# Graph network layers with edge gathers, attention and gated messages

A Trainium2 kernel in raw Bass, and a series of changes to it. Each change is traced through the code, then its result is given.

The kernel keeps 6250 nodes as 49 blocks of 128 in SBUF and walks the sorted edges as 220 groups of four 128-edge tiles. For each group of a summing pass Pool gathers node rows by indirect DMA, VectorE builds one-hot matrices, TensorE transposes them, picks the block's own rows and sums the messages by matmul, ScalarE applies the functions, and VectorE adds the sums into `ACC`. `run_pipeline` gives every stage a lag, unrolls the first and last steps and puts the middle ones in a `Fori` of eight steps. Each stage raises at least one counter of `P`, and the readers and next writers of a slot wait, directly or through another stage, for counts computed from their group and the base that `begin` took. Node-wise work between the passes runs in up to four chained lanes, closed by `barrier()`.

## The inputs

The reference program's inputs, by name, type and shape:

~~~text
x: float32 [6250, 128]
src: int32 [106250]
dst: int32 [106250]
edge_weight: float32 [106250]
L0_gnn_reaction_features: float32 [3125, 128]
L0_gnn_W: float32 [2, 128, 128]
L0_gnn_att: float32 [2, 256]
L0_gnn_bias: float32 [2, 128]
L0_gnn_gamma: float32 [2, 128]
L0_gnn_beta: float32 [2, 128]
L1_gnn_mW1: float32 [256, 128]
L1_gnn_mb1: float32 [128]
L1_gnn_mW2: float32 [128, 128]
L1_gnn_mb2: float32 [128]
L1_gnn_uW1: float32 [256, 128]
L1_gnn_ub1: float32 [128]
L1_gnn_uW2: float32 [128, 128]
L1_gnn_ub2: float32 [128]
L2_gnn_W_src: float32 [128, 128]
L2_gnn_b_src: float32 [128]
L2_gnn_W_dst: float32 [128, 128]
L2_gnn_b_dst: float32 [128]
L2_gnn_W1a: float32 [128, 128]
L2_gnn_W1b: float32 [128, 128]
L2_gnn_b1: float32 [128]
L2_gnn_W2: float32 [128, 128]
L2_gnn_b2: float32 [128]
L2_gnn_W3: float32 [128, 128]
L2_gnn_b3: float32 [128]
L2_gnn_ln_g: float32 [128]
L2_gnn_ln_b: float32 [128]
L2_gnn_Wg1a: float32 [128, 128]
L2_gnn_Wg1b: float32 [128, 128]
L2_gnn_bg1: float32 [128]
L2_gnn_Wg2: float32 [128, 1]
L2_gnn_bg2: float32 [1]
L2_gnn_W_out: float32 [128, 128]
L2_gnn_b_out: float32 [128]
L3_gnn_W1: float32 [128, 128]
L3_gnn_a_src1: float32 [4, 32]
L3_gnn_a_dst1: float32 [4, 32]
L3_gnn_b1: float32 [128]
L3_gnn_W2: float32 [128, 128]
L3_gnn_a_src2: float32 [4, 32]
L3_gnn_a_dst2: float32 [4, 32]
L3_gnn_b2: float32 [128]
~~~

## The kernel

This version passes the check below. Parts that the changes do not touch are left out, as marked.

~~~python
from contextlib import ExitStack
import numpy as np
import concourse.bass as bass
from concourse import mybir
F32 = mybir.dt.float32
I32 = mybir.dt.int32
BF16 = mybir.dt.bfloat16
ALU = mybir.AluOpType
ACT = mybir.ActivationFunctionType
AX = mybir.AxisListType
N = 6250
K = 106250
D = 128
RF = 3125
NB = 49
P0, C0 = 125, 850
TC = 10
NG = 220
NT = 4 * NG
U = 8
BIG = 1e30
TINY = 1e-37
EPS = 1e-5
TW = 132
GROUPS = [(b, min(4, NB - b)) for b in range(0, NB, 4)]
def build(nc, a, out):
    ctx = ExitStack()
    dram = lambda n, s, d=F32: nc.dram_tensor(n, s, d, kind="Internal").ap()
    sb = lambda n, s, d=F32: ctx.enter_context(nc.sbuf_tensor(n, s, d))
    sem = lambda n: ctx.enter_context(nc.semaphore(n))
    with ctx:
# ... lines 32 to 34 left out
        X = sb("X", [128, NB, D])
        H = sb("H", [128, NB, D])
        ACC = sb("ACC", [128, NB, 133])
        B2 = sb("B2", [128, NB * 260])
        REC = sb("REC", [128, 2, NT, 4])
        IDX = sb("IDX", [128, 3, NT], I32)
        MX = sb("MX", [128, NB, 4])
        NV = sb("NV", [128, NB, 12])
        WT = sb("WT", [128, 1400])
        WK = sb("WK", [128, 8800])
        ident = sb("ident", [128, 128])
        iof = sb("iof", [128, 128])
        STG = sb("STG", [128, 4, 4], I32)
        PS = ctx.enter_context(nc.psum_tensor("PS", [128, 8, 512], F32))
        BLK = REC[:, :, :, 3].bitcast(I32)
        ENG = {"pe": nc.tensor, "dve": nc.vector, "act": nc.scalar, "pool": nc.gpsimd, "sp": nc.sync}
        prog = {k: [] for k in ENG}
        class Count:
            def __init__(self, name):
                self.sem, self.at = sem(name), 0
# ... lines 55 to 57 left out
        def barrier():
            bar.at += 5
            goal = bar.at
            for e in ENG:
                def f(eng, goal=goal, e=e, landed=[(c.sem, c.at) for c in chain_d if c.at]):
                    if e == "sp":
                        for s_, v_ in landed:
                            eng.wait_ge(s_, v_)
                    eng.drain().then_inc(bar.sem, 1)
                    eng.wait_ge(bar.sem, goal)
                prog[e].append(f)
        def chains(gens):
            lists = [list(g) for g in gens]
            lanes = [[] for _ in range(min(len(lists), 4))]
            for i, l in enumerate(lists):
                lanes[i % len(lanes)] += l
            for n in range(max(len(l) for l in lanes)):
                for i, l in enumerate(lanes):
                    if n >= len(l):
                        continue
                    e, fn = l[n]
                    cc, cd = chain_c[i], chain_d[i]
                    wc, wd = cc.at, cd.at
                    if e == "sp":
                        k = fn(None)
                        cd.at += 16 * k
                    else:
                        cc.at += 1
                    def f(eng, e=e, fn=fn, cc=cc, cd=cd, wc=wc, wd=wd):
                        if wc:
                            eng.wait_ge(cc.sem, wc)
                        if wd:
                            eng.wait_ge(cd.sem, wd)
                        if e == "sp":
                            fn(lambda o, i_: eng.dma_start(o, i_, allow_slow_non_contiguous=True).then_inc(cd.sem, 16))
                        else:
                            fn(eng).then_inc(cc.sem, 1)
                    prog[e].append(f)
        def dmas(pairs):
            def fn(start):
                if start is not None:
                    for o, i in pairs:
                        start(o, i)
                return len(pairs)
            return ("sp", fn)
        def op(e, name, *args, **kw):
            return (e, lambda eng: call(eng, name)(*args, **kw))
# ... lines 105 to 122 left out
        def many(e, calls):
            def fn(eng):
                for name, args, kw in calls:
                    last = call(eng, name)(*args, **kw)
                return last
            return (e, fn)
        def row(v):
            return v.rearrange("(o d) -> o d", o=1)
        OBV = [X, H, ACC]
        ob_at = []
        o, j = 0, 0
        CH = C0 // TC
# ... lines 135 to 154 left out
        T_ = WK[0:P0, 1000:1490]
        V_ = [WK[0:P0, 1500 + 500 * i:1990 + 500 * i] for i in range(4)]
# ... lines 157 to 163 left out
        IN_ = [WK[0:P0, 4400 + 500 * i:4890 + 500 * i] for i in range(2)]
        LT = WK[0:P0, 5400:5464].bitcast(BF16)
        ON = WK[0:P0, 5500:5564].bitcast(BF16)
# ... lines 167 to 192 left out
        for o in range(2):
# ... lines 194 to 205 left out
            def f(eng):
                for ch in range(CH):
                    eng.tensor_tensor(
                        ob_at[ch].rearrange("p (b t) -> p b t", t=TC),
                        blkf[:, ch * TC:ch * TC + TC].unsqueeze(1).broadcast_to([P0, NB, TC]),
                        iof[0:P0, 0:NB].unsqueeze(2).broadcast_to([P0, NB, TC]),
                        ALU.is_equal).then_inc(c_ob.sem, 1)
            prog["dve"].append(f)
            def f(eng, a_ob=a_ob):
                for ch in range(CH):
                    eng.wait_ge(c_ob.sem, a_ob + ch + 1)
                    mm = eng.matmul(PS[0:P0, 0, 0:490], ON[:, 0:P0], ob_at[ch], start=(ch == 0), stop=(ch == CH - 1))
                mm.then_inc(c_mm.sem, 1)
# ... lines 219 to 234 left out
            def f(eng, a_v=a_v):
                for ch in range(CH):
                    if ch >= 2:
                        eng.wait_ge(c_v.sem, a_v + ch - 1)
                    q = 2 * (ch % 2)
                    eng.matmul(PS[0:P0, q, 0:490], LT[:, 0:P0], ob_at[ch], start=True, stop=True)
                    eng.matmul(PS[0:P0, q + 1, 0:490], ON[:, 0:P0], ob_at[ch], start=True,
                               stop=True).then_inc(c_mm.sem, 1)
            prog["pe"].append(f)
            def f(eng, a_mm=a_mm, a_x=a_x):
                x = a_x
                for ch in range(CH):
# ... lines 247 to 249 left out
                    I_ = IN_[ch % 2]
# ... lines 251 to 280 left out
            def f(eng, o=o, goal=s_sc.at + 16 * C0):
                for t in range(C0):
                    eng.indirect_dma_start(
                        out=recd[o], out_offset=bass.IndirectOffsetOnAxis(ap=posi[:, t:t + 1], axis=0),
                        in_=rec[:, t, :], in_offset=None).then_inc(s_sc.sem, 16)
                eng.wait_ge(s_sc.sem, goal)
            prog["pool"].append(f)
# ... lines 288 to 294 left out
            if o == 1:
                steps.append(op("dve", "tensor_scalar", IDX[:, 2, :], REC[:, 1, :, 1].bitcast(I32),
                                RF - 1, None, ALU.min))
            chains([steps])
            barrier()
        def run_pipeline(stages):
            for e, list_ in stages.items():
                L = max(lag for lag, _ in list_)
                j0 = -(-(L + 8) // U) * U
                j1 = NG // U * U
                def f(eng, list_=list_, L=L, j0=j0, j1=j1):
                    def step(j, u):
                        for lag, fn in list_:
                            if isinstance(j, int) and not 0 <= j - lag < NG:
                                continue
                            fn(eng, j - lag, (u - lag) % U)
                    for j in range(j0):
                        step(j, j % U)
                    with eng.Fori(j0 // U, j1 // U) as i:
                        for u in range(U):
                            step(i * U + u, u)
                    for j in range(j1, NG + L):
                        step(j, j % U)
                prog[e].append(f)
        P = {n: Count("p_" + n) for n in ("ix", "oh", "pt", "ot", "sv", "e", "ex", "r", "ag", "u", "x", "m",
                                          "zt", "h1", "p2", "h2", "p3", "z3", "mv", "th", "rs", "gf")}
        PG_ = [Count(f"p_g{r}") for r in range(4)]
        def blocks(eng, o, g):
            _, v = nc.values_load_multi_w_load_instructions(
                BLK[0:1, o, bass.ds(g * 4, 4)], engines=[eng.engine], min_val=0, max_val=NB - 1,
                skip_runtime_bounds_check_because="node numbers are below 6250, so blocks are below 49")
            return v
        def begin():
            return {n: c.at for n, c in P.items()}, [c.at for c in PG_]
        def end(counts):
            for n, k in counts.items():
                P[n].at += k * NG
            for c in PG_:
                c.at += 64 * (NG // 4)
        def wait(eng, n, at, g, ahead=1, k=1):
            if isinstance(g, int) and g + ahead <= 0:
                return
            eng.wait_ge(P[n].sem, (g + ahead) * k + at[n])
        def gather(idx, table, G, at, atg, last):
            def fn(eng, g, r):
                wait(eng, last, at, g, -3)
                wait(eng, "gf", at, g, 0)
                eng.wait_ge(bar.sem, 5)
                eng.tensor_copy(STG[:, r % 4, :], IDX[:, idx, bass.ds(g * 4, 4)]
                                if not isinstance(g, int) else IDX[:, idx, g * 4:g * 4 + 4]).then_inc(P["gf"].sem, 1)
                wait(eng, "gf", at, g, 1)
                eng.wait_ge(bar.sem, 5)
                for k in range(4):
                    eng.indirect_dma_start(
                        out=G[:, r % 4, k, :], out_offset=None, in_=table,
                        in_offset=bass.IndirectOffsetOnAxis(ap=STG[:, r % 4, k:k + 1], axis=0)
                    ).then_inc(PG_[r % 4].sem, 16)
            return fn
        def gathered(eng, g, r, atg):
            if isinstance(g, int):
                eng.wait_ge(PG_[r % 4].sem, atg[r % 4] + 64 * (g // 4 + 1))
            else:
                eng.wait_ge(PG_[r % 4].sem, (g - r % 4) * 16 + (64 + atg[r % 4]))
        def sl(t, g, n=4):
            return slice(g * n, g * n + n) if isinstance(g, int) else bass.ds(g * n, n)
        def low(o, g):
            return REC[:, o, sl(None, g), 0].unsqueeze(2).broadcast_to([128, 4, 128])
        io4 = iof[:, :].unsqueeze(1).broadcast_to([128, 4, 128])
        def onehot(o, OH, cmp, at, free):
            def fn(eng, g, r):
                wait(eng, free, at, g, -7)
                eng.tensor_tensor(OH[:, r, :, :], io4, low(o, g), cmp).then_inc(P["oh"].sem, 1)
            return fn
        def pe_t(OH, at, bank):
            def fn(eng, g, r):
                wait(eng, "oh", at, g)
                wait(eng, "ot", at, g, -len(bank) + 1)
                for k in range(4):
                    t = eng.transpose(PS[:, bank[r % len(bank)], 128 * k:128 * k + 128], OH[:, r, k, :], ident[:, :])
                t.then_inc(P["pt"].sem, 1)
            return fn
        def act_ot(OT, at, bank):
            def fn(eng, g, r):
                wait(eng, "pt", at, g)
                wait(eng, "sv", at, g, -1)
                eng.activation(OT[:, r % 2, :], PS[:, bank[r % len(bank)], :], ACT.Copy).then_inc(P["ot"].sem, 1)
            return fn
        def pe_sv(o, OT, SELF, W, SV, at, free, nbuf):
            def fn(eng, g, r):
                v = blocks(eng, o, g)
                wait(eng, "ot", at, g)
                wait(eng, free, at, g, -nbuf + 1)
                for k in range(4):
                    mm = eng.matmul(SV(r, k), OT[:, r % 2, 128 * k:128 * k + 128],
                                    SELF[:, bass.ds(v[k] * W, W)], start=True, stop=True)
                mm.then_inc(P["sv"].sem, 1)
            return fn
        def pe_ag(OH, R, W, AG, at, nbuf):
            def fn(eng, g, r):
                wait(eng, "r", at, g)
                wait(eng, "x", at, g, -nbuf + 1, 4)
                for k in range(4):
                    mm = eng.matmul(AG(r, k), OH[:, r, k, :], R[:, r % 2, k, 0:W], start=True, stop=True)
                mm.then_inc(P["ag"].sem, 1)
            return fn
        def dve_u(o, W, AG, at):
            accf = ACC[:, :, :].rearrange("p b d -> p (b d)")
            def fn(eng, g, r):
                v = blocks(eng, o, g)
                wait(eng, "ag", at, g)
                for k in range(4):
                    d = accf[:, bass.ds(v[k] * 133, W)]
                    wait(eng, "x", at, g * 4 + k, 0)
                    eng.tensor_tensor(d, d, AG(r, k), ALU.add).then_inc(P["x"].sem, 1)
            return fn
        wk = [0]
        def work(*shape, dt=F32):
            n = int(np.prod(shape))
            v = WK[:, wk[0]:wk[0] + n]
            wk[0] += n
            assert wk[0] <= 8800, wk[0]
            if len(shape) > 1:
                names = "abcd"[:len(shape)]
                v = v.rearrange("p (" + " ".join(names) + ") -> p " + " ".join(names),
                                **{names[i]: shape[i] for i in range(1, len(shape))})
            return v
        def max_pass(o, Hn):
            wk[0] = 0
            G = work(4, 4, 4)
            OH = work(8, 4, 128)
            XR = work(2, 4 * Hn, 128) if Hn == 1 else work(1, 4 * Hn, 128)
            TM = work(2, 4, Hn)
            nx = 2 if Hn == 1 else 1
            at, atg = begin()
            mxf = MX[:, :, :].rearrange("p b h -> p (b h)")
            def act_x(eng, g, r):
                gathered(eng, g, r, atg)
                wait(eng, "oh", at, g)
                wait(eng, "pt", at, g, -nx + 1)
                for k in range(4):
                    for h in range(Hn):
                        i = eng.activation(XR[:, r % nx, k * Hn + h, :], OH[:, r, k, :], ACT.Identity,
                                           bias=G[:, r % 4, k, h:h + 1], scale=-BIG)
                i.then_inc(P["e"].sem, 1)
            def pe(eng, g, r):
                wait(eng, "e", at, g)
                wait(eng, "m", at, g, -1)
                for k in range(4):
                    for h in range(Hn):
                        q = k * Hn + h
                        bank = (r % 2) * Hn + q // 4
                        t = eng.transpose(PS[:, bank, 128 * (q % 4):128 * (q % 4) + 128], XR[:, r % nx, q, :],
                                          ident[:, :])
                t.then_inc(P["pt"].sem, 1)
            def dve_m(eng, g, r):
                wait(eng, "pt", at, g)
                wait(eng, "x", at, g, -1, 4)
                eng.tensor_reduce(
                    TM[:, r % 2, :, :].rearrange("p k h -> p (k h)"),
                    PS[:, (r % 2) * Hn:(r % 2) * Hn + Hn, :].rearrange("p b (q n) -> p (b q) n", n=128),
                    AX.X, ALU.max).then_inc(P["m"].sem, 1)
            def dve_u2(eng, g, r):
                v = blocks(eng, o, g)
                wait(eng, "m", at, g)
                for k in range(4):
                    d = mxf[:, bass.ds(v[k] * 4, Hn)]
                    wait(eng, "x", at, g * 4 + k, 0)
                    eng.tensor_tensor(d, d, TM[:, r % 2, k, :], ALU.max).then_inc(P["x"].sem, 1)
            run_pipeline({
                "pool": [(0, gather(o, stab, G, at, atg, "e"))],
                "dve": [(4, dve_u2), (3, dve_m), (0, onehot(o, OH, ALU.not_equal, at, "e"))],
                "act": [(1, act_x)],
                "pe": [(2, pe)],
            })
            end({"gf": 1, "oh": 1, "e": 1, "pt": 1, "m": 1, "x": 4})
            barrier()
        def attention_pass(o, idx, kind):
            wk[0] = 0
            Hn = 4 if kind == "gat" else 1
            KS = {"a1": 2, "a2": 1, "gat": 8}[kind]
            WR = {"a1": 130, "a2": 129, "gat": 132}[kind]
            G = work(4, 4, TW)
            OH = work(8, 4, 128)
            OT = work(2, 512)
            R = work(2, 4, 133)
            E = work(2, 4, Hn)
            LR = work(2, 4, Hn)
            DD = work(2, 4, Hn)
            VA = work(2, 4)
            EX = work(4, 4, Hn)
            at, atg = begin()
            SELF = B2[:, 0:NB * KS]
            SV = lambda r, k: PS[:, 2 + r % 2, k * KS:k * KS + KS]
            AG = lambda r, k: PS[:, 4 + 2 * (r % 2) + k // 2, 256 * (k % 2):256 * (k % 2) + WR]
            svv = lambda r, c, n: PS[:, 2 + r % 2, 0:4 * KS].rearrange("p (k s) -> p k s", s=KS)[:, :, c:c + n]
            def d_e(eng, g, r):
                gathered(eng, g, r, atg)
                wait(eng, "sv", at, g)
                wait(eng, "ex", at, g, -1)
                q = r % 2
                n0 = P["e"]
                w = lambda i: eng.wait_ge(n0.sem, g * 4 + (i + at["e"]))
                es = G[:, r % 4, :, 128:128 + Hn]
                t, s = G[:, r % 4, :, 128:129], G[:, r % 4, :, 129:130]
                a0 = es if kind != "a2" else t
                eng.tensor_tensor(E[:, q, :, :], a0, svv(r, 0, Hn), ALU.add).then_inc(n0.sem, 1)
                eng.tensor_scalar(VA[:, q, :], REC[:, o, sl(None, g), 0], 0.0, None, ALU.is_ge).then_inc(n0.sem, 1)
                w(2)
                eng.scalar_tensor_tensor(LR[:, q, :, :], E[:, q, :, :], 0.2, E[:, q, :, :], ALU.mult,
                                         ALU.max).then_inc(n0.sem, 1)
                w(3)
                sh = s if kind == "a2" else svv(r, Hn, Hn)
                eng.tensor_tensor(E[:, q, :, :], LR[:, q, :, :], sh, ALU.subtract).then_inc(n0.sem, 1)
                w(4)
                eng.tensor_tensor(DD[:, q, :, :], E[:, q, :, :], VA[:, q, :].unsqueeze(2).broadcast_to([128, 4, Hn]),
                                  ALU.mult).then_inc(P["p2"].sem, 1)
            def a_ex(eng, g, r):
                wait(eng, "p2", at, g)
                wait(eng, "r", at, g, -3)
                eng.activation(EX[:, r % 4, :, :], DD[:, r % 2, :, :], ACT.Exp).then_inc(P["ex"].sem, 1)
            def d_r(eng, g, r):
                wait(eng, "ex", at, g)
                wait(eng, "ag", at, g, -1)
                q = r % 2
                if kind == "gat":
                    eng.tensor_copy(R[:, q, :, 128:132], EX[:, r % 4, :, :])
                    eng.tensor_tensor(
                        R[:, q, :, 0:128].rearrange("p k (h c) -> p k h c", c=32),
                        G[:, r % 4, :, 0:128].rearrange("p k (h c) -> p k h c", c=32),
                        EX[:, r % 4, :, :].unsqueeze(3).broadcast_to([128, 4, 4, 32]), ALU.mult).then_inc(P["r"].sem, 1)
                    return
                w2 = REC[:, o, sl(None, g), 2]
                if kind == "a1":
                    eng.tensor_copy(R[:, q, :, 128:129], EX[:, r % 4, :, :])
                eng.scalar_tensor_tensor(R[:, q, :, WR - 1], w2, -1.0, w2, ALU.mult, ALU.max)
                eng.tensor_tensor(LR[:, q, :, 0], EX[:, r % 4, :, 0], w2, ALU.mult).then_inc(P["p3"].sem, 1)
                wait(eng, "p3", at, g)
                eng.tensor_tensor(R[:, q, :, 0:128], G[:, r % 4, :, 0:128],
                                  LR[:, q, :, 0:1].broadcast_to([128, 4, 128]), ALU.mult).then_inc(P["r"].sem, 1)
            run_pipeline({
                "pool": [(0, gather(idx, tab[TW], G, at, atg, "r"))],
                "dve": [(6, dve_u(o, WR, AG, at)), (4, d_r), (3, d_e), (0, onehot(o, OH, ALU.is_equal, at, "ag"))],
                "act": [(3, a_ex), (1, act_ot(OT, at, [0, 1]))],
                "pe": [(5, pe_ag(OH, R, WR, AG, at, 2)), (2, pe_sv(o, OT, SELF, KS, SV, at, "p2", 2)),
                       (1, pe_t(OH, at, [0, 1]))],
            })
            end({"gf": 1, "oh": 1, "pt": 1, "ot": 1, "sv": 1, "e": 4, "p2": 1, "ex": 1, "r": 1, "ag": 1, "x": 4,
                 "p3": 0 if kind == "gat" else 1})
            barrier()
        def l1_pass():
            wk[0] = 0
            G = work(4, 4, 128)
            OH = work(8, 4, 128)
            OT = work(2, 512)
            R = work(2, 4, 133)
            Z = B2[:, 6400:7424].rearrange("p (a b) -> p a b", b=512)
            at, atg = begin()
            SELF = B2[:, 0:NB * 128]
            SV = lambda r, k: PS[:, 2 + r % 2, 128 * k:128 * k + 128]
            AG = lambda r, k: PS[:, 4 + 2 * (r % 2) + k // 2, 256 * (k % 2):256 * (k % 2) + 129]
            def d_z(eng, g, r):
                gathered(eng, g, r, atg)
                wait(eng, "sv", at, g)
                wait(eng, "r", at, g, -1)
                eng.tensor_tensor(Z[:, r % 2, :], PS[:, 2 + r % 2, :], G[:, r % 4, :, :].rearrange("p k d -> p (k d)"),
                                  ALU.add).then_inc(P["e"].sem, 1)
            def a_r(eng, g, r):
                wait(eng, "e", at, g)
                wait(eng, "ag", at, g, -1)
                eng.activation(R[:, r % 2, :, 0:128], Z[:, r % 2, :].rearrange("p (k d) -> p k d", d=128),
                               ACT.Relu).then_inc(P["r"].sem, 1)
            chains([[op("dve", "memset", R[:, :, :, 128], 1.0)]])
            barrier()
            run_pipeline({
                "pool": [(0, gather(0, tab[128], G, at, atg, "e"))],
                "dve": [(5, dve_u(0, 129, AG, at)), (3, d_z), (0, onehot(0, OH, ALU.is_equal, at, "ag"))],
                "act": [(3, a_r), (1, act_ot(OT, at, [0, 1]))],
                "pe": [(4, pe_ag(OH, R, 129, AG, at, 2)), (2, pe_sv(0, OT, SELF, 128, SV, at, "e", 2)),
                       (1, pe_t(OH, at, [0, 1]))],
            })
            end({"gf": 1, "oh": 1, "pt": 1, "ot": 1, "sv": 1, "e": 1, "r": 1, "ag": 1, "x": 4})
            barrier()
        def l2_pass(W2, W3, Wg2, b2c, b3b, bg2h):
            wk[0] = 0
            OH = work(8, 4, 128)
            OT = work(2, 512)
            R = work(2, 4, 133)
            H2 = work(512)
            Z3 = work(2, 512)
            BN = work(2, 4, 6)
            MV = work(2, 4, 2)
            VE, RS, TH, GW = work(2, 4), work(2, 4), work(2, 4), work(2, 4)
            PW = work(4)
            hf = H[:, :, :].rearrange("p b d -> p (b d)")
            G = hf[:, 0:4096].rearrange("p (r k d) -> p r k d", r=4, k=4)
            Z, HG = hf[:, 4096:5120], hf[:, 5120:6144]
            at, atg = begin()
            SELF = B2[:, 0:NB * 256]
            SV = lambda r, k: PS[:, 1 + k // 2, 256 * (k % 2):256 * (k % 2) + 256]
            svf = PS[:, 1:3, :].rearrange("p b d -> p (b d)")
            ztf = PS[:, 3:5, :].rearrange("p b d -> p (b d)")
            AG = lambda r, k: PS[:, 6 + k // 2, 129 * (k % 2):129 * (k % 2) + 129]
            GL = PS[:, 7, 300:304]
            def d_z(eng, g, r):
                gathered(eng, g, r, atg)
                wait(eng, "sv", at, g)
                wait(eng, "zt", at, g, 0)
                eng.tensor_tensor(Z, svf, G[:, r % 4, :, :].rearrange("p k d -> p (k d)"),
                                  ALU.add).then_inc(P["e"].sem, 1)
            def p_zt(eng, g, r):
                wait(eng, "e", at, g)
                wait(eng, "h1", at, g, 0)
                for c in range(2):
                    for k in range(4):
                        t = eng.transpose(PS[:, 3 + c, 128 * k:128 * k + 128],
                                          Z[:, 256 * k + 128 * c:256 * k + 128 * c + 128], ident[:, :])
                t.then_inc(P["zt"].sem, 1)
            def a_h1(eng, g, r):
                wait(eng, "zt", at, g)
                wait(eng, "p3", at, g, 0)
                eng.activation(HG, ztf, ACT.Gelu).then_inc(P["h1"].sem, 1)
            def p_2(eng, g, r):
                wait(eng, "h1", at, g)
                wait(eng, "z3", at, g, 0)
                eng.matmul(PS[:, 5, :], W2, HG[:, 0:512], start=True, stop=True).then_inc(P["p2"].sem, 1)
            def a_h2(eng, g, r):
                wait(eng, "p2", at, g)
                wait(eng, "p3", at, g, 0)
                eng.activation(H2, PS[:, 5, :], ACT.Gelu, bias=b2c).then_inc(P["h2"].sem, 1)
            def p_3(eng, g, r):
                wait(eng, "h2", at, g)
                wait(eng, "th", at, g, 0)
                wait(eng, "x", at, g, -2, 4)
                for k in range(4):
                    eng.matmul(PS[:, 5, 128 * k:128 * k + 128], H2[:, 128 * k:128 * k + 128], W3, start=True, stop=True)
                for k in range(4):
                    mm = eng.matmul(GL[:, k:k + 1], HG[:, 512 + 128 * k:640 + 128 * k], Wg2, start=True, stop=True)
                mm.then_inc(P["p3"].sem, 1)
            def a_th(eng, g, r):
                wait(eng, "p3", at, g)
                wait(eng, "r", at, g, -1)
                eng.activation(TH[:, r % 2, :], GL, ACT.Tanh, bias=bg2h, scale=0.5).then_inc(P["th"].sem, 1)
            def d_z3(eng, g, r):
                q = r % 2
                wait(eng, "p3", at, g)
                wait(eng, "rs", at, g, -1)
                eng.tensor_tensor(Z3[:, q, :].rearrange("p (k d) -> p k d", d=128),
                                  PS[:, 5, :].rearrange("p (k d) -> p k d", d=128),
                                  b3b.unsqueeze(1).broadcast_to([128, 4, 128]), ALU.add).then_inc(P["z3"].sem, 1)
                wait(eng, "z3", at, g)
                for k in range(4):
                    i = eng.bn_stats(BN[:, q, k, :], Z3[:, q, 128 * k:128 * k + 128])
                i.then_inc(P["m"].sem, 1)
                wait(eng, "m", at, g * 2, 1)
                for k in range(4):
                    i = eng.bn_aggr(MV[:, q, k, :], BN[:, q, k, :])
                i.then_inc(P["m"].sem, 1)
                wait(eng, "m", at, g * 2, 2)
                eng.tensor_scalar(VE[:, q, :], MV[:, q, :, 1], EPS, None, ALU.add).then_inc(P["mv"].sem, 1)
            def q_rs(eng, g, r):
                wait(eng, "mv", at, g)
                wait(eng, "r", at, g, -1)
                eng.wait_ge(bar.sem, 5)
                eng.tensor_tensor(RS[:, r % 2, :], VE[:, r % 2, :], PW, ALU.pow).then_inc(P["rs"].sem, 1)
            def d_r(eng, g, r):
                q = r % 2
                wait(eng, "th", at, g)
                wait(eng, "rs", at, g)
                wait(eng, "ag", at, g, -1)
                eng.tensor_scalar(R[:, q, :, 128], TH[:, q, :], 0.5, 0.5, ALU.mult, ALU.add).then_inc(P["ex"].sem, 1)
                wait(eng, "ex", at, g)
                eng.tensor_tensor(GW[:, q, :], R[:, q, :, 128], RS[:, q, :], ALU.mult).then_inc(P["ix"].sem, 1)
                wait(eng, "ix", at, g)
                for k in range(4):
                    i = eng.tensor_scalar(R[:, q, k, 0:128], Z3[:, q, 128 * k:128 * k + 128], MV[:, q, k, 0:1],
                                          GW[:, q, k:k + 1], ALU.subtract, ALU.mult)
                i.then_inc(P["r"].sem, 1)
            ag = pe_ag(OH, R, 129, AG, at, 1)
            def p_ag(eng, g, r):
                if isinstance(g, int):
                    eng.wait_ge(P["th"].sem, at["th"] + min(g + 3, NG))
                else:
                    wait(eng, "th", at, g, 3)
                ag(eng, g, r)
            chains([[op("dve", "memset", PW, -0.5)]])
            barrier()
            run_pipeline({
                "pool": [(6, q_rs), (0, gather(0, tab[256], G, at, atg, "e"))],
                "dve": [(9, dve_u(0, 129, AG, at)), (7, d_r), (6, d_z3), (3, d_z),
                        (0, onehot(0, OH, ALU.is_equal, at, "ag"))],
                "act": [(6, a_th), (5, a_h2), (4, a_h1), (1, act_ot(OT, at, [0]))],
                "pe": [(6, p_3), (5, p_2), (8, p_ag), (4, p_zt),
                       (2, pe_sv(0, OT, SELF, 256, SV, at, "e", 1)), (1, pe_t(OH, at, [0]))],
            })
            end({"gf": 1, "oh": 1, "pt": 1, "ot": 1, "sv": 1, "e": 1, "zt": 1, "h1": 1, "p2": 1, "h2": 1, "p3": 1,
                 "th": 1, "z3": 1, "m": 2, "mv": 1, "rs": 1, "ex": 1, "ix": 1, "r": 1, "ag": 1, "x": 4})
            barrier()
        def bcast(v, n):
            return row(v).broadcast_to([128, n])
        def flat(t):
            return t.rearrange("p b d -> p (b d)")
        def stats(T, n0=0):
            return [
                many("dve", [("bn_stats", (BNN[:, b, :], T[:, b, 0:128]), {}) for b in range(NB)]),
                many("dve", [("bn_aggr", (MVN[:, b, :], BNN[:, b, :]), {}) for b in range(NB)]),
                op("dve", "tensor_scalar", RSN, MVN[:, :, 1], EPS, None, ALU.add),
                op("dve", "memset", PWN, -0.5),
                op("pool", "tensor_tensor", RSN, RSN, PWN, ALU.pow),
            ]
        BNN = WK[:, 8000:8294].rearrange("p (b s) -> p b s", s=6)
        MVN = WK[:, 8300:8398].rearrange("p (b s) -> p b s", s=2)
        RSN, PWN, NMN = WK[:, 8400:8449], WK[:, 8450:8499], WK[:, 8500:8549]
        S1, S2, S3 = WK[:, 8550:8599], WK[:, 8600:8649], WK[:, 8650:8699]
        def norm_relu():
            return stats(X) + [
                op("dve", "stt", NMN, MVN[:, :, 0], -1.0, RSN, ALU.mult, ALU.mult),
                many("act", [("act", (H[:, b, :], X[:, b, :], ACT.Relu),
                              {"bias": NMN[:, b:b + 1], "scale": RSN[:, b:b + 1]}) for b in range(NB)]),
            ]
        def lane_buf(i, n, k=512):
            return WK[:, 2048 * 0 + k * (4 * n + i):k * (4 * n + i) + k]
        def turn(lane, T, b0, n, dst):
            bank = 2 * lane
            return [
                many("pe", [("transpose", (PS[:, bank, 128 * k:128 * k + 128], T(b0 + k), ident[:, :]), {})
                            for k in range(n)]),
                op("act", "act", dst[:, 0:128 * n], PS[:, bank, 0:128 * n], ACT.Copy),
            ]
        def product(lane, n, terms, W):
            calls = []
            for k in range(n):
                for j, (HT, w) in enumerate(terms):
                    calls.append(("matmul", (prod(lane, n, W)[:, k, :], HT[:, 128 * k:128 * k + 128], w),
                                  {"start": j == 0, "stop": j == len(terms) - 1}))
            return many("pe", calls)
        def prod(lane, n, W):
            return PS[:, 2 * lane:2 * lane + 2, :].rearrange("p b (q c) -> p (b q) c", c=256)[:, 0:n, 0:W]
        def lanes(make):
            chains([make(i % 4, b0, n) for i, (b0, n) in enumerate(GROUPS)])
            barrier()
        def rep(v, n):
            return v.unsqueeze(1).broadcast_to([128, n, v.shape[1]])
        def rows_of(table, b0, n, w):
            return table[b0 * 128:(b0 + n) * 128, 0:w].rearrange("(b p) c -> p b c", p=128)
        chains([[
            op("dve", "memset", X[:, NB - 1, :], 0.0),
            dmas([(X[:, b:b + 4, :], rows_of(a["x"], b, 4, 128)) for b in range(0, NB - 1, 4)] + [
                  (X[0:N - (NB - 1) * 128, NB - 1, :], a["x"][(NB - 1) * 128:N, :])]),
        ] + norm_relu()])
        barrier()
        for l in range(2):
            Wc = WT[:, 0:130]
            att = WT[:, 130:132]
            bia, gam, bet = (WT[:, 140 + 128 * i:268 + 128 * i] for i in range(3))
            WTt = lane_buf(0, 0)[:, 0:128]
            RFt = ACC[:, 0:25, 0:128]
            steps = [
                dmas([(Wc[:, 0:128], a["L0_gnn_W"][l]),
                      (att, a["L0_gnn_att"][l].rearrange("(c p) -> p c", p=128)),
                      (bia, bcast(a["L0_gnn_bias"][l], 128)),
                      (gam, bcast(a["L0_gnn_gamma"][l], 128)),
                      (bet, bcast(a["L0_gnn_beta"][l], 128))]),
                op("pe", "transpose", PS[:, 0, 0:128], Wc[:, 0:128], ident[:, :]),
                op("act", "act", WTt, PS[:, 0, 0:128], ACT.Copy),
                op("pe", "matmul", PS[:, 0, 0:2], WTt, att, start=True, stop=True),
                op("dve", "tensor_copy", Wc[:, 128:130], PS[:, 0, 0:2]),
                op("dve", "memset", ACC[:, 24, 0:128], 0.0),
                dmas([(RFt[:, b:b + 4, :], rows_of(a["L0_gnn_reaction_features"], b, 4, 128))
                      for b in range(0, 24, 4)] + [
                      (RFt[0:RF - 24 * 128, 24, :], a["L0_gnn_reaction_features"][24 * 128:RF, :])]),
                op("dve", "memset", flat(NV[:, :, :]), 0.0),
                op("dve", "memset", flat(MX[:, :, :]), -BIG),
            ]
            chains([steps])
            barrier()
            def l0_nodes(i, b0, n):
                HT = lane_buf(i, 0)
                TS = WK[:, 2048 + 4 * TW * i:2048 + 4 * TW * (i + 1)].rearrange("p (b c) -> p b c", c=TW)
                out_ = turn(i, lambda b: H[:, b, :], b0, n, HT) + [
# ... lines 774 to 776 left out
                    op("dve", "tensor_copy", NV[:, b0:b0 + n, 0], TS[:, 0:n, 128]),
                    dmas([(rows_of(tab[TW], b0, n, TW), TS[:, 0:n, :])]),
                ]
                if b0 < 25:
# ... lines 781 to 786 left out
            lanes(l0_nodes)
            chains([[dmas([(rows_of(stab, 0, NB, 4), NV[:, :, 0:4])])]])
            barrier()
            max_pass(0, 1)
            SF = B2[:, 0:NB * 2].rearrange("p (b c) -> p b c", c=2)
# ... lines 792 to 801 left out
            chains([[
                op("dve", "tensor_scalar", S1, ACC[:, :, 128], TINY, None, ALU.max),
                op("dve", "recip", S1, S1),
                op("dve", "tensor_scalar", S2, ACC[:, :, 129], TINY, None, ALU.max),
                op("dve", "recip", S2, S2),
                op("dve", "tensor_scalar", S3, ACC[:, :, 129], 0.0, None, ALU.is_gt),
# ... lines 808 to 819 left out
            A = ACC[:, :, 0:128]
# ... lines 821 to 849 left out
        SQ = B2[:, 0:NB * 128].rearrange("p (b c) -> p b c", c=128)
        def l1_nodes(i, b0, n):
            HT, TS = lane_buf(i, 0), lane_buf(i, 1).rearrange("p (b c) -> p b c", c=128)
            return turn(i, lambda b: H[:, b, :], b0, n, HT) + [
                product(i, n, [(HT, w1)], 256),
                op("act", "act", TS[:, 0:n, :], prod(i, n, 256)[:, :, 0:128], ACT.Copy),
                op("dve", "tensor_tensor", SQ[:, b0:b0 + n, :], prod(i, n, 256)[:, :, 128:256], rep(mb1, n), ALU.add),
                dmas([(rows_of(tab[128], b0, n, 128), TS[:, 0:n, :])]),
            ]
        lanes(l1_nodes)
        l1_pass()
        def l1_after(i, b0, n):
            HT, HU, TS = lane_buf(i, 0), lane_buf(i, 1), lane_buf(i, 2).rearrange("p (b c) -> p b c", c=128)
# ... lines 863 to 917 left out
        SB = B2[:, 0:NB * 256].rearrange("p (b c) -> p b c", c=256)
        def l2_nodes(i, b0, n):
            HT = WK[:, 2048 + 512 * i:2560 + 512 * i]
            TS = WK[:, 4096 + 960 * 0 + 1024 * i:5120 + 1024 * i].rearrange("p (b c) -> p b c", c=256)
            return turn(i, lambda b: H[:, b, :], b0, n, HT) + [
                product(i, n, [(HT, Wsd[0])], 256),
                op("dve", "tensor_tensor", TS[:, 0:n, :], prod(i, n, 256), rep(bsr[0], n), ALU.add),
                dmas([(rows_of(tab[256], b0, n, 256), TS[:, 0:n, :])]),
                product(i, n, [(HT, Wsd[1])], 256),
                op("dve", "tensor_tensor", SB[:, b0:b0 + n, :], prod(i, n, 256), rep(bsr[1], n), ALU.add),
            ]
        lanes(l2_nodes)
        l2_pass(W2, W3, Wg2, b2c, b3b, bg2)
        def l2_after(i, b0, n):
            HT, TS, TU = (lane_buf(i, j) for j in range(3))
            TS, TU = (v.rearrange("p (b c) -> p b c", c=128) for v in (TS, TU))
# ... lines 934 to 946 left out
        HN = B2[:, 400:400 + NB * TW].rearrange("p (b c) -> p b c", c=TW)
        SF = B2[:, 0:NB * 8].rearrange("p (b c) -> p b c", c=8)
        for d in range(2):
# ... lines 950 to 968 left out
            def l3_nodes(i, b0, n):
                HT = lane_buf(i, 0)
                return turn(i, lambda b: H[:, b, :], b0, n, HT) + [
                    product(i, n, [(HT, Wc)], 136),
                    op("dve", "tensor_copy", HN[:, b0:b0 + n, :], prod(i, n, 136)[:, :, 0:132]),
                    op("dve", "tensor_copy", SF[:, b0:b0 + n, 0:4], prod(i, n, 136)[:, :, 132:136]),
                ]
# ... lines 976 to 1011 left out
            def _(eng, name=name):
                for f in prog[name]:
                    f(eng)
def kernel(**inputs):
# ... lines 1016 to 1019 left out
    for name, v in inputs.items():
        v = np.ascontiguousarray(v)
        arrays["in_" + name] = v
        aps[name] = nc.dram_tensor("in_" + name, v.shape, mybir.dt.from_np(v.dtype), kind="ExternalInput").ap()
    out = nc.dram_tensor("out_0", (N, D), F32, kind="ExternalOutput").ap()
# ... lines 1025 to 1028 left out
~~~

## The check

Each version is built for the chip and then run in the instruction-level simulator with its race detector on. The run must end, and the outputs must be finite and agree with the reference within bounds. A version can fail by a data race (a PSUM bank conflict among them), a semaphore race, a deadlock, NaN or inf, wrong values, a read of memory that it has not written, or a refusal by the build. The simulator fills memory that was never written with NaN and refuses most reads of bytes that still belong to an earlier tile.

## Change 1, to the kernel above

~~~diff
--- before.py
+++ after.py
@@ -335,21 +335,20 @@
             if isinstance(g, int) and g + ahead <= 0:
                 return
             eng.wait_ge(P[n].sem, (g + ahead) * k + at[n])
-        def gather(idx, table, G, at, atg, last):
-            def fn(eng, g, r):
+        def gather(idx, table, G, at, last):
+            def numbers(eng, g, r):
                 wait(eng, last, at, g, -3)
                 wait(eng, "gf", at, g, 0)
-                eng.wait_ge(bar.sem, 5)
-                eng.tensor_copy(STG[:, r % 4, :], IDX[:, idx, bass.ds(g * 4, 4)]
-                                if not isinstance(g, int) else IDX[:, idx, g * 4:g * 4 + 4]).then_inc(P["gf"].sem, 1)
-                wait(eng, "gf", at, g, 1)
-                eng.wait_ge(bar.sem, 5)
+                eng.tensor_copy(STG[:, r % 4, :], IDX[:, idx, sl(None, g)]).then_inc(P["gf"].sem, 1)
+            def rows(eng, g, r):
+                if isinstance(g, int):
+                    wait(eng, "gf", at, g, 1)
                 for k in range(4):
                     eng.indirect_dma_start(
                         out=G[:, r % 4, k, :], out_offset=None, in_=table,
                         in_offset=bass.IndirectOffsetOnAxis(ap=STG[:, r % 4, k:k + 1], axis=0)
                     ).then_inc(PG_[r % 4].sem, 16)
-            return fn
+            return [(0, numbers), (1, rows)]
         def gathered(eng, g, r, atg):
             if isinstance(g, int):
                 eng.wait_ge(PG_[r % 4].sem, atg[r % 4] + 64 * (g // 4 + 1))
@@ -461,7 +460,7 @@
                     wait(eng, "x", at, g * 4 + k, 0)
                     eng.tensor_tensor(d, d, TM[:, r % 2, k, :], ALU.max).then_inc(P["x"].sem, 1)
             run_pipeline({
-                "pool": [(0, gather(o, stab, G, at, atg, "e"))],
+                "pool": gather(o, stab, G, at, "e"),
                 "dve": [(4, dve_u2), (3, dve_m), (0, onehot(o, OH, ALU.not_equal, at, "e"))],
                 "act": [(1, act_x)],
                 "pe": [(2, pe)],
@@ -532,7 +531,7 @@
                 eng.tensor_tensor(R[:, q, :, 0:128], G[:, r % 4, :, 0:128],
                                   LR[:, q, :, 0:1].broadcast_to([128, 4, 128]), ALU.mult).then_inc(P["r"].sem, 1)
             run_pipeline({
-                "pool": [(0, gather(idx, tab[TW], G, at, atg, "r"))],
+                "pool": gather(idx, tab[TW], G, at, "r"),
                 "dve": [(6, dve_u(o, WR, AG, at)), (4, d_r), (3, d_e), (0, onehot(o, OH, ALU.is_equal, at, "ag"))],
                 "act": [(3, a_ex), (1, act_ot(OT, at, [0, 1]))],
                 "pe": [(5, pe_ag(OH, R, WR, AG, at, 2)), (2, pe_sv(o, OT, SELF, KS, SV, at, "p2", 2)),
@@ -566,7 +565,7 @@
             chains([[op("dve", "memset", R[:, :, :, 128], 1.0)]])
             barrier()
             run_pipeline({
-                "pool": [(0, gather(0, tab[128], G, at, atg, "e"))],
+                "pool": gather(0, tab[128], G, at, "e"),
                 "dve": [(5, dve_u(0, 129, AG, at)), (3, d_z), (0, onehot(0, OH, ALU.is_equal, at, "ag"))],
                 "act": [(3, a_r), (1, act_ot(OT, at, [0, 1]))],
                 "pe": [(4, pe_ag(OH, R, 129, AG, at, 2)), (2, pe_sv(0, OT, SELF, 128, SV, at, "e", 2)),
@@ -583,7 +582,7 @@
             Z3 = work(2, 512)
             BN = work(2, 4, 6)
             MV = work(2, 4, 2)
-            VE, RS, TH, GW = work(2, 4), work(2, 4), work(2, 4), work(2, 4)
+            VE, RS, TH, GW, GT = (work(2, 4) for _ in range(5))
             PW = work(4)
             hf = H[:, :, :].rearrange("p b d -> p (b d)")
             G = hf[:, 0:4096].rearrange("p (r k d) -> p r k d", r=4, k=4)
@@ -646,6 +645,8 @@
                     i = eng.bn_stats(BN[:, q, k, :], Z3[:, q, 128 * k:128 * k + 128])
                 i.then_inc(P["m"].sem, 1)
                 wait(eng, "m", at, g * 2, 1)
+                wait(eng, "th", at, g)
+                eng.tensor_scalar(GT[:, q, :], TH[:, q, :], 0.5, 0.5, ALU.mult, ALU.add)
                 for k in range(4):
                     i = eng.bn_aggr(MV[:, q, k, :], BN[:, q, k, :])
                 i.then_inc(P["m"].sem, 1)
@@ -654,16 +655,13 @@
             def q_rs(eng, g, r):
                 wait(eng, "mv", at, g)
                 wait(eng, "r", at, g, -1)
-                eng.wait_ge(bar.sem, 5)
                 eng.tensor_tensor(RS[:, r % 2, :], VE[:, r % 2, :], PW, ALU.pow).then_inc(P["rs"].sem, 1)
             def d_r(eng, g, r):
                 q = r % 2
-                wait(eng, "th", at, g)
                 wait(eng, "rs", at, g)
                 wait(eng, "ag", at, g, -1)
-                eng.tensor_scalar(R[:, q, :, 128], TH[:, q, :], 0.5, 0.5, ALU.mult, ALU.add).then_inc(P["ex"].sem, 1)
-                wait(eng, "ex", at, g)
-                eng.tensor_tensor(GW[:, q, :], R[:, q, :, 128], RS[:, q, :], ALU.mult).then_inc(P["ix"].sem, 1)
+                eng.tensor_copy(R[:, q, :, 128], GT[:, q, :])
+                eng.tensor_tensor(GW[:, q, :], GT[:, q, :], RS[:, q, :], ALU.mult).then_inc(P["ix"].sem, 1)
                 wait(eng, "ix", at, g)
                 for k in range(4):
                     i = eng.tensor_scalar(R[:, q, k, 0:128], Z3[:, q, 128 * k:128 * k + 128], MV[:, q, k, 0:1],
@@ -679,7 +677,7 @@
             chains([[op("dve", "memset", PW, -0.5)]])
             barrier()
             run_pipeline({
-                "pool": [(6, q_rs), (0, gather(0, tab[256], G, at, atg, "e"))],
+                "pool": [(6, q_rs)] + gather(0, tab[256], G, at, "e"),
                 "dve": [(9, dve_u(0, 129, AG, at)), (7, d_r), (6, d_z3), (3, d_z),
                         (0, onehot(0, OH, ALU.is_equal, at, "ag"))],
                 "act": [(6, a_th), (5, a_h2), (4, a_h1), (1, act_ot(OT, at, [0]))],
@@ -687,7 +685,7 @@
                        (2, pe_sv(0, OT, SELF, 256, SV, at, "e", 1)), (1, pe_t(OH, at, [0]))],
             })
             end({"gf": 1, "oh": 1, "pt": 1, "ot": 1, "sv": 1, "e": 1, "zt": 1, "h1": 1, "p2": 1, "h2": 1, "p3": 1,
-                 "th": 1, "z3": 1, "m": 2, "mv": 1, "rs": 1, "ex": 1, "ix": 1, "r": 1, "ag": 1, "x": 4})
+                 "th": 1, "z3": 1, "m": 2, "mv": 1, "rs": 1, "ix": 1, "r": 1, "ag": 1, "x": 4})
             barrier()
         def bcast(v, n):
             return row(v).broadcast_to([128, n])
~~~

The change splits `gather` into `numbers` and, one step later, `rows`, drops the `bar.sem` waits on the Pool engine, and computes the gate in `d_z3` into the new buffer `GT`. Two things are to be checked: whether the copy into `STG` has finished before `rows` reads it inside the `Fori` body, and whether `GT` is complete before `d_r` reads it and `TH` is unread before `a_th` rewrites it.

In each step Pool runs `numbers` for group j, then `rows` for group j-1. `numbers` asks through `wait(eng, "gf", at, g, 0)` for j counts of `gf`, so copies 0 to j-1 have completed before `rows` reads slot (j-1) % 4 of `STG`. Step 220 has no `numbers`; there `g` is the integer 219 and `rows` waits itself. A slot returns after four groups, behind `wait(eng, last, at, g, -3)`, whose stage used the gathered rows. Pool passed `bar.sem` at a goal of at least 5 in `barrier()`, so the dropped waits held nothing back.

`d_z3` waits for `th` of its group, writes `GT`, issues four `bn_aggr` and waits for their count of `m`; `mv` and `rs` follow before `d_r` reads `GT`. The Trainium skill, "VectorE: DVE Perf Modes", counts a semaphore as enough between a vector write and its read. `a_th` of group g+2 rewrites `TH` only at g+1 counts of `r`, the last from `d_r` of group g. `d_r` stops raising `ex` and `end` stops counting it, so later bases agree.

Verdict: it passes the check.

Result: the version passed the check.

## Change 2, to the kernel above

~~~diff
--- before.py
+++ after.py
@@ -683,7 +683,7 @@
                 "dve": [(9, dve_u(0, 129, AG, at)), (7, d_r), (6, d_z3), (3, d_z),
                         (0, onehot(0, OH, ALU.is_equal, at, "ag"))],
                 "act": [(6, a_th), (5, a_h2), (4, a_h1), (1, act_ot(OT, at, [0]))],
-                "pe": [(6, p_3), (5, p_2), (8, p_ag), (4, p_zt),
+                "pe": [(6, p_3), (5, p_2), (8, pe_ag(OH, R, 129, AG, at, 1)), (4, p_zt),
                        (2, pe_sv(0, OT, SELF, 256, SV, at, "e", 1)), (1, pe_t(OH, at, [0]))],
             })
             end({"gf": 1, "oh": 1, "pt": 1, "ot": 1, "sv": 1, "e": 1, "zt": 1, "h1": 1, "p2": 1, "h2": 1, "p3": 1,
~~~

The change puts plain `pe_ag` in place of the wrapper `p_ag` in `l2_pass`, so these matmuls no longer wait on `P["th"]` two groups ahead (`g + 3` counts). Two things are to be checked: whether `a_th`'s reads of `GL` in PSUM bank 7 are kept apart from the `AG` matmuls writing that bank, and whether `pe_ag`'s remaining waits on `r` and `x` order every other access to banks 6 and 7.

`AG` puts k = 2 and 3 into bank 7, and `GL` is `PS[:, 7, 300:304]`: one bank, the same 128 partitions. In step 8 PE issues `p_3` for group 2, `p_2` for group 3, then `pe_ag` for group 0. `p_3` asks for two counts of `th`, from `a_th` of groups 0 and 1, and its `p3` admits `a_th` of group 2. `p_2` asks for `h1` of group 3, which ScalarE issues before that `a_th`, and for three counts of `z3`; the third comes from `d_z3` of group 2, which waits for `p3`. `pe_ag` asks for one count of `r`, and its `x` wait returns at group 0.

So nothing puts the read of `GL` by `a_th` of group 2 before the write of `AG(r, 2)`. The Trainium skill, "PSUM — Partial Sum Buffer", makes two engines on one bank and quadrant a collision, reads included.

The `x` waits in `pe_ag` and `p_3` do cover the reads of `dve_u`, and `GL` and `AG` writes share PE's program order.

Verdict: it fails with a data race.

Result: the version failed with a data race.

~~~text
PsumBankConflict: PSUM bank conflict (core 0): PE WRITE(PS) and the earlier Activation READ(PS) both use PSUM bank 7, partitions 0-31, and nothing orders them: the earlier instruction is Activation instruction #4287 and engine PE is only synchronized with Activation instructions through #4285. Two engines may not access one 2048-byte PSUM bank within the same 32-partition quadrant at the same time, reads included and whether or not their bytes overlap (here partitions 0-127 on Activation and 0-127 on PE): the bank is one single-ported RAM per partition and the hardware does not arbitrate. On trn2 the NEFF runs to completion and NRT reports TRAINIUM_NC_ERROR_TYPE_PSUM_COLLISION (NRT_EXEC_COMPLETED_WITH_ERR, code 1004), a colliding read can return corrupted data and a colliding Activation or DVE write is mostly dropped; measured for every pairing of a PE write, an Activation read or write and a DVE read or write in one block, clean across quadrants and across banks. Order the two with a semaphore wait, or put them on different banks. (neuron-cc's scheduler fences such pairs, in a pass concourse does not run; Tile serializes the accesses to each PSUM bank.)
[cut]
~~~

## Change 3, to the kernel above

~~~diff
--- before.py
+++ after.py
@@ -738,7 +738,7 @@
             return table[b0 * 128:(b0 + n) * 128, 0:w].rearrange("(b p) c -> p b c", p=128)
         chains([[
             op("dve", "memset", X[:, NB - 1, :], 0.0),
-            dmas([(X[:, b:b + 4, :], rows_of(a["x"], b, 4, 128)) for b in range(0, NB - 1, 4)] + [
+            dmas([(X[:, 0:NB - 1, :], a["x"][0:(NB - 1) * 128, :].rearrange("(b p) d -> p b d", p=128)),
                   (X[0:N - (NB - 1) * 128, NB - 1, :], a["x"][(NB - 1) * 128:N, :])]),
         ] + norm_relu()])
         barrier()
@@ -759,8 +759,7 @@
                 op("pe", "matmul", PS[:, 0, 0:2], WTt, att, start=True, stop=True),
                 op("dve", "tensor_copy", Wc[:, 128:130], PS[:, 0, 0:2]),
                 op("dve", "memset", ACC[:, 24, 0:128], 0.0),
-                dmas([(RFt[:, b:b + 4, :], rows_of(a["L0_gnn_reaction_features"], b, 4, 128))
-                      for b in range(0, 24, 4)] + [
+                dmas([(RFt[:, 0:24, :], a["L0_gnn_reaction_features"][0:24 * 128, :].rearrange("(b p) d -> p b d", p=128)),
                       (RFt[0:RF - 24 * 128, 24, :], a["L0_gnn_reaction_features"][24 * 128:RF, :])]),
                 op("dve", "memset", flat(NV[:, :, :]), 0.0),
                 op("dve", "memset", flat(MX[:, :, :]), -BIG),
~~~

The change replaces the four-block loads of `a["x"]` and of `a["L0_gnn_reaction_features"]` with one DMA of 48 blocks and one of 24, leaving the tail loads alone. Two things are to be checked: whether one `dma_start` may carry the whole `X[:, 0:NB - 1, :]` pattern with all its row runs, and whether the strided `RFt[:, 0:24, :]` load fits one DMA and fills the same rows.

The source view sends row 128b + p to partition p, block b, which is the mapping of `rows_of`, and rows 0 to 6143 lie below 6250. One run of the source is 128 floats, so the load of `X[:, 0:NB - 1, :]` takes 128 * 48 = 6144 runs. The slowest dim is 128 on both sides. By the Trainium skill, "DMA: Bandwidth & Descriptors", such a copy uses 16 engines, here with 384 runs and one semaphore descriptor each, far below the limit of 65,535. `dmas` returns 2, `cd.at` grows by 32, and two `.then_inc(cd.sem, 16)` deliver 32 before `norm_relu()` starts.

`RFt` lies in `ACC` with 133 floats between blocks. Block 23 ends at element 3186 of a row of 6517, and partitions stay in dim 0. The load has 128 * 24 = 3072 runs, 192 per engine. It reads rows 0 to 3071 of 3125; the tail line already fits whole rows into 128 columns, so `:` and `0:w` name the same ones. The 53 tail rows go to block 24, behind its `memset` in the same chain.

Verdict: it passes the check.

Result: the version passed the check.

## Change 4, on top of change 1

~~~diff
--- before.py
+++ after.py
@@ -645,8 +645,6 @@
                     i = eng.bn_stats(BN[:, q, k, :], Z3[:, q, 128 * k:128 * k + 128])
                 i.then_inc(P["m"].sem, 1)
                 wait(eng, "m", at, g * 2, 1)
-                wait(eng, "th", at, g)
-                eng.tensor_scalar(GT[:, q, :], TH[:, q, :], 0.5, 0.5, ALU.mult, ALU.add)
                 for k in range(4):
                     i = eng.bn_aggr(MV[:, q, k, :], BN[:, q, k, :])
                 i.then_inc(P["m"].sem, 1)
@@ -655,6 +653,7 @@
             def q_rs(eng, g, r):
                 wait(eng, "mv", at, g)
                 wait(eng, "r", at, g, -1)
+                eng.wait_ge(bar.sem, 5)
                 eng.tensor_tensor(RS[:, r % 2, :], VE[:, r % 2, :], PW, ALU.pow).then_inc(P["rs"].sem, 1)
             def d_r(eng, g, r):
                 q = r % 2
~~~

The change removes from `d_z3` the wait on `P["th"]` and the `tensor_scalar` that computes `GT` from `TH`, and adds a `bar.sem` wait before the `pow` in `q_rs`. Two things are to be checked: whether `GT[:, q, :]` holds the current group's gate when `d_r` reads it, and whether the waits left in `q_rs` order the reads of `VE` and the writes of `RS`.

`GT` is the fifth `work(2, 4)` of `l2_pass`. The buffers in front of it take 4096, 1024, 1064, 512, 1024, 48, 16 and four times 8 columns, so `GT` is columns 7816 to 7823 of `WK`. The removed `tensor_scalar` was its only writer in the pass. Before the pass, `l2_nodes` wrote there: `TS` of lane 3 spans columns 7168 to 8191, and that lane's last group, `b0` = 44, leaves columns 136 to 143 of block 46's projected rows under `GT`.

`d_r` copies these numbers into `R[:, q, :, 128]` and multiplies them by `RS` in `GW`, the same four for every group of one parity. They are finite, but they are not the gate of any edge, so both the weights and the messages summed into `ACC` are wrong.

In `q_rs`, g+1 counts of `mv` put the write of `VE` first, and g-1 counts of `r` put the read of `RS` in `d_r` of group g-2 first. The added wait for 5 was already met at `barrier()`. Order holds; the values do not.

Verdict: it gives wrong values.

Result: the version gave wrong values.

~~~text
output 0 (6250, 128): relative error 1.369e+00 (under 2e-2 is asked for); farthest at (3832, 42): -84.29364013671875 for 52.70101547241211
~~~
